# Reordering of the prologue: layer-norm roots, s1 and s2 score preparation, column mean, and the interleaving of the first adjacency chunks with the uv factors

A Trainium2 kernel in raw Bass, reviewed for correctness before it was run.

## The reference

~~~python
import numpy as np
import jax
import jax.numpy as jnp
def _softmax(x, axis=-1):
    return jax.nn.softmax(x, axis=axis)
def _gelu(x):
    return jax.nn.gelu(x, approximate=True)
def _silu(x):
    return jax.nn.silu(x)
def _sigmoid(x):
    return jax.nn.sigmoid(x)
def _layernorm(x, axis=-1, eps=1e-05):
    m = jnp.mean(x, axis=axis, keepdims=True)
    v = jnp.var(x, axis=axis, keepdims=True)
    return (x - m) / jnp.sqrt(v + eps)
def _scatter_add(tgt, idx, src, axis=0):
    return tgt.at[idx].add(src)
def _segment_sum(src, seg, n):
    return jax.ops.segment_sum(src, seg, n)
kernel_name = 'mk_adj_preln_d1_adj_r2_48ab88'
def setup_inputs(seed: int=0):
    np.random.seed(seed)
    _w = jnp.asarray
    def _rec_inputs():
        import jax
        import jax.numpy as jnp
        _gk = jax.random.key(seed)
        x = -0.0005207 + 1.001 * jax.random.normal(jax.random.fold_in(_gk, 1), (8192, 128), jnp.float32)
        _w = (1.0 + jnp.arange(8192, dtype=jnp.float32)) ** (-0.5)
        _w = _w / _w.mean()
        _pij = jnp.clip(0.00195312 * _w[:, None] * _w[None, :], 0.0, 1.0)
        _a = jax.random.uniform(jax.random.fold_in(_gk, 2), (8192, 8192)) < _pij
        adj = _a.astype(jnp.int32)
        return (x, adj)
    x, adj = _rec_inputs()
    def _L0_gnn_setup():
        import jax, jax.numpy as jnp
        import numpy as np
        ALPHA = 0.2
        NEG_INF = -9000000000000000.0
        key = jax.random.key(seed)
        k1, k2, k3, k4 = jax.random.split(key, 4)
        N, F_in, F_out = (4096, 128, 128)
        x = jax.random.normal(k1, (N, F_in), dtype=jnp.float32)
        adj = jax.random.randint(k2, (N, N), 0, 2, dtype=jnp.int32)
        W = jax.random.normal(k3, (F_in, F_out), dtype=jnp.float32) * (1.0 / np.sqrt(F_in))
        a = jax.random.normal(k4, (2 * F_out, 1), dtype=jnp.float32) * 0.05
        return {'x': x, 'adj': adj, 'W': W, 'a': a}
    _L0_gnn_all = _L0_gnn_setup()
    _L0_gnn_in = {k: v for k, v in _L0_gnn_all.items() if k in ('W', 'a')}
    del _L0_gnn_all
    return {'x': x, 'adj': adj, 'L0_gnn_W': _L0_gnn_in['W'], 'L0_gnn_a': _L0_gnn_in['a']}
def reference(x, adj, L0_gnn_W, L0_gnn_a):
    import jax
    import jax.numpy as jnp
    def _L0_gnn_ref(x, adj, W, a):
        import jax, jax.numpy as jnp
        import numpy as np
        ALPHA = 0.2
        NEG_INF = -9000000000000000.0
        h = x @ W
        F_out = h.shape[1]
        a1 = a[:F_out, 0]
        a2 = a[F_out:, 0]
        s1 = h @ a1
        s2 = h @ a2
        e = jax.nn.leaky_relu(s1[:, None] + s2[None, :], negative_slope=ALPHA)
        scores = jnp.where(adj > 0, e, NEG_INF)
        attention = jax.nn.softmax(scores, axis=1)
        h_prime = attention @ h
        return jax.nn.elu(h_prime)
    h = jnp.maximum(_layernorm(x, axis=-1), 0.0)
    x = x + _L0_gnn_ref(h, adj, L0_gnn_W, L0_gnn_a)
    return x
_drawn_inputs = setup_inputs
def setup_inputs(seed=0):
    import zlib
    import numpy as np
    out = dict(_drawn_inputs(seed))
    spreads = {}
    factors = {}
    for name, (base, spread) in spreads.items():
        noise = np.random.default_rng([zlib.crc32(name.encode()), seed]).standard_normal(out[name].shape)
        drawn = base * np.exp(spread * noise) if base else spread * noise
        out[name] = jnp.asarray(drawn.astype(out[name].dtype))
    for name, factor in factors.items():
        out[name] = (out[name] * factor).astype(out[name].dtype)
    return out
~~~

## The kernel before

This version passed the check below.

Parts that the change does not touch are left out, as marked.

~~~python
import concourse.bass as bass
from concourse import mybir
from contextlib import ExitStack
dt = mybir.dt
ALU = mybir.AluOpType
ACT = mybir.ActivationFunctionType
AX = mybir.AxisListType
RMAX = bass.bass_isa.ReduceOp.max
ALPHA = 0.2
EPS = 1e-5
PLUS, MINUS = 0x20, 0x10
NOEDGE = PLUS | MINUS
PLUS4, MINUS4 = PLUS * 0x01010101, MINUS * 0x01010101
MINUS_RESCALE = 4.0
FP16_TOP = 32768.0
def build(nc, x, adj, W, a, out):
    N, F = x.shape
    P = 128
    NB = N // P
    NQ = 4
    QC = N // NQ
    NH = 2
    CC = QC // NH
    NS = 4
    NT = CC // 128
    NK = 4
    NJ = NH * NT * NK
    NI = NB // 2
    CH = 2 * NH
    R = F + 1
    CW = CC // 4
    G = NJ // NK
    XP = 4
    GP = G // XP
# ... lines 35 to 40 left out
    with ctx:
        def sb(name, shape, d):
            return ctx.enter_context(nc.sbuf_tensor(name, shape, d))
        def bank(name):
            return ctx.enter_context(nc.psum_tensor(name, [P, 512], f32))
        def sem(name):
            return ctx.enter_context(nc.semaphore(name))
# ... lines 48 to 77 left out
        s1col = sb("s1col", [P, NB], f32)
        small = sb("small", [P, 12], f32)
        hn_t_high = sb("hn_t_high", [P, G // 2, NK * P], f32)
        bexp = sb("bexp", [P, 2, NJ], f32)
        bscaled = sb("bscaled", [P, 2, NJ], f32)
# ... lines 83 to 89 left out
        low_start = 3 * NJ // 4 * 4 * R
        hn_t_low = uv_flat[:, low_start:low_start + N].bitcast(f32).rearrange("p (m n) -> p m n", n=NK * P)
        hn_t = [hn_t_low[:, m, :] for m in range(G // 2)] + [hn_t_high[:, m, :] for m in range(G // 2)]
        uv32 = hn[:, :, :, :].rearrange("p (i w) k f -> p i w k f", w=2)
# ... lines 94 to 109 left out
        misc_ps = acc_minus[1]
        mean_ps = acc_minus[1][:, 0:F]
        x_landed = [sem(f"x_landed{i}") for i in range(XP)]
        w_landed = sem("w_landed")
        adj_landed = [sem(f"adj_landed{q}") for q in range(CH)]
# ... lines 115 to 125 left out
        turned = sem("turned")
        evac_dve = sem("evac_dve")
        evac_act = sem("evac_act")
        s1_mm = sem("s1_mm")
        s1_transposed = sem("s1_transposed")
        s1_spread_mm = sem("s1_spread_mm")
        s1bias_ready = sem("s1bias_ready")
        s1col_ready = sem("s1col_ready")
        minus_one = sem("minus_one")
        s2_mm = sem("s2_mm")
        s2_copied = sem("s2_copied")
        s2_step = sem("s2_step")
        s2max_ready = sem("s2max_ready")
        bexp_ready = sem("bexp_ready")
        aexp_ready = sem("aexp_ready")
        mean_step = sem("mean_step")
        mean_mm = sem("mean_mm")
        rstd_ready = sem("rstd_ready")
        s2_part = sem("s2_part")
        bscaled_ready = sem("bscaled_ready")
        den_ready = sem("den_ready")
        h_mm = sem("h_mm")
        uv32_ready = sem("uv32_ready")
        high_ready = sem("high_ready")
        low_pool = sem("low_pool")
        low_dve = sem("low_dve")
        noedge_dve = sem("noedge_dve")
        noedge_act = sem("noedge_act")
        signs_ready = sem("signs_ready")
        code_ready = sem("code_ready")
        code_turned = sem("code_turned")
        masks_ready = sem("masks_ready")
        chunk_summed = sem("chunk_summed")
        pair_factors = sem("pair_factors")
        plus_scaled = sem("plus_scaled")
        both_added = sem("both_added")
        sums_ready = sem("sums_ready")
# ... lines 163 to 167 left out
        FINISH_STEPS = 10
        S_ACT = 1
        S_DVE = NS - S_ACT
        block = ctx.enter_context(nc.Block())
        def parity(n, q):
            return q % 2 if isinstance(n, int) and n == 0 else q // NH
        def half(n, q):
            return q // 2 if isinstance(n, int) and n == 0 else q % NH
        def load_adj(eng, n, q, quarters):
            for g in quarters:
                eng.dma_start(raw_slot[q][32 * g:32 * g + 32, :, :],
                              adj_view[g, half(n, q), :, 2 * n + parity(n, q), :, :]).then_inc(adj_landed[q], 16)
        def load_x(eng, i, quarters):
            for g in quarters:
                eng.dma_start(x_sb[:, GP * i:GP * (i + 1), g, :], x_quarters[g, :, GP * i:GP * (i + 1), :])\
                    .then_inc(x_landed[i], 16)
        def by_set(group):
            return group.rearrange("f (k g b) -> f k g b", k=NK, g=NQ)
        def by_node(bank_):
            return bank_[:, :].rearrange("f (g b k) -> f k g b", g=NQ, k=NK)
        def by_quarter(row, i):
            return row.rearrange("p (g t) -> p g t", g=NQ)[:, :, NK * XP * i:NK * XP * (i + 1)]
        def lows_pool(gr):
            return gr + 1 + (gr + 1) // 2
        def lows_dve(gr):
            return gr // 2 + 1
        def low_part(eng, gr, w):
            lo = uv[:, NK * gr:NK * gr + NK, 2 * R * w + R:2 * R * w + R + F]
            hi = uv[:, NK * gr:NK * gr + NK, 2 * R * w:2 * R * w + F]
            return eng.tensor_tensor(lo, uv32[:, gr % 2, w, :, :], hi, ALU.subtract)
        @block.sync
        def _(sp):
            sp.dma_start(w_sb[:, :], W).then_inc(w_landed, 16)
            for i in range(2):
                sp.dma_start(a_sb[:, i:i + 1], a[i * F:(i + 1) * F, :]).then_inc(w_landed, 16)
            for i in range(XP):
                load_x(sp, i, range(NQ))
            for q in range(CH):
# ... lines 206 to 228 left out
        def _(pool):
# ... lines 230 to 237 left out
            for i in range(XP):
                gr = GP * i + GP - 1
                part = slice(NQ * gr, NQ * gr + NQ)
                def along(row):
                    return ln[:, row, part].rearrange("p (g o) -> p g o", o=1).to_broadcast([P, NQ, F])
                pool.wait_ge(rstd_ready, i + 1)
                if i:
# ... lines 245 to 248 left out
                pool.tensor_tensor(hn[:, gr % 4, :, :], hn[:, gr % 4, :, :], along(7), ALU.mult)\
                    .then_inc(hn_pool, 1)
            pool.wait_ge(s2_step, 1)
            pool.partition_all_reduce(small[:, 1:2], small[:, 0:1], P, RMAX).then_inc(s2max_ready, 1)
            for gr in range(G):
                for w in range(1 + gr % 2):
# ... lines 255 to 257 left out
        def _(act):
            def edge_bytes(n, q, load=None, first=False):
                c = CH * n + q
                slot = q % 2
                if load is not None:
                    act.wait_ge(noedge_dve, c - 1)
                    act.wait_ge(noedge_act, c - 1)
                    load_adj(act, *load, (2, 3))
                act.wait_ge(adj_landed[q], 64 * n + 64)
                if not first:
                    act.wait_ge(code_turned, c - 1)
                act.activation(noedge[:, slot, S_DVE * CC:].bitcast(dt.int8),
                               raw_slot[q][:, S_DVE:, :].rearrange("p s c -> p (s c)"),
                               ACT.Sign, scale=2.0, bias=small[:, 7:8]).then_inc(noedge_act, 1)
            def signs(n, q, groups):
                h, slot = half(n, q), q % 2
                for s in groups:
                    act.activation(code[:, slot, s * CC:(s + 1) * CC], s2row[:, h * CC:(h + 1) * CC],
                                   ACT.Sign, bias=s1bias_at(n, q, s)).then_inc(signs_ready, 1)
            def chunk(n, q, load=None):
                edge_bytes(n, q, load)
                signs(n, q, range(NS))
            def s1bias_at(n, q, s):
                b = 2 * n + parity(n, q)
                return s1bias[:, bass.ds(b, 1), s:s + 1].rearrange("p b s -> p (b s)")
            def scale_plus(pair, par):
                first = isinstance(pair, int) and pair == 0
                act.wait_ge(chunk_summed, CH * pair + (3 + par if first else NH * par + NH))
                act.wait_ge(pair_factors, pair + 1)
                act.activation(scaled_plus[:, par, :], acc_plus[par][:, 0:2 * R], ACT.Copy,
# ... lines 288 to 291 left out
            def elu_exponential(pair):
                act.wait_ge(finish_step, FINISH_STEPS * pair + 8)
                act.activation(yexp[:, :, :], ymin[:, :, :], ACT.Exp).then_inc(elu_exp, 1)
            def root(i):
                part = slice(i * NB // XP, (i + 1) * NB // XP)
                act.wait_ge(var_ready, i + 1)
                act.activation(ln[:, 2, part], ln[:, 1, part], ACT.Sqrt).then_inc(root_ready, 1)
            def normalise(gr):
                act.wait_ge(rstd_ready, gr // GP + 1)
                if gr >= 4:
                    act.wait_ge(turned, gr - 3)
                for g in range(NQ):
                    b = NQ * gr + g
                    ins = act.activation(hn[:, gr % 4, g, :], x_sb[:, gr, g, :], ACT.Identity,
                                         scale=ln[:, 7, b:b + 1], bias=ln[:, 3, b:b + 1])
                ins.then_inc(hn_act, 1)
            def evacuate(gr):
                act.wait_ge(turned, gr + 1)
                act.activation(by_set(hn_t[gr]), by_node(work[gr % 4]), ACT.Relu,
                               accum_out=colsum[:, gr:gr + 1]).then_inc(evac_act, 1)
            def s2_rows(i):
                act.wait_ge(s2_mm, i + 1)
                act.activation(s2row[:, 512 * i:512 * (i + 1)].rearrange("p (m b k) -> p m k b", k=NK, b=32),
                               s2_ps[i % 2][:, :].rearrange("p (m k b) -> p m k b", k=NK, b=32),
                               ACT.Copy).then_inc(s2_copied, 1)
            root(0)
            for gr in range(G):
                if gr % GP == GP - 1:
                    if gr // GP + 1 < XP:
                        root(gr // GP + 1)
                else:
                    normalise(gr)
                if gr == 3:
                    act.wait_ge(weights_step, 4)
                    act.activation(small[:, 3:4], small[:, 2:3], ACT.Sqrt, scale=float(F)).then_inc(bound_root, 1)
                if gr >= 2 and gr % 2:
                    evacuate(gr - 2)
                if gr in (9, 13):
                    s2_rows(gr // 4 - 2)
            act.wait_ge(minus_one, 1)
            edge_bytes(0, 0, first=True)
            evacuate(G - 1)
            s2_rows(2)
            act.wait_ge(s1bias_ready, 1)
            signs(0, 0, (0, 1))
            s2_rows(3)
            signs(0, 0, (2, 3))
            def high_parts(gr):
                for w in range(2):
                    act.wait_ge(uv32_ready, 2 * gr + w + 1)
                    act.activation(uv[:, NK * gr:NK * gr + NK, 2 * R * w:2 * R * w + F],
                                   uv32[:, gr % 2, w, :, :], ACT.Copy).then_inc(high_ready, 1)
            act.wait_ge(s2_step, 3)
            act.activation(bexp[:, 0, :], s2_turned[:, :, 0], ACT.Exp, bias=small[:, 4:5]).then_inc(bexp_ready, 1)
            act.activation(bexp[:, 1, :], s2_turned[:, :, 0], ACT.Exp, bias=small[:, 5:6],
                           scale=ALPHA).then_inc(bexp_ready, 1)
            high_parts(0)
            edge_bytes(0, 1, first=True)
            high_parts(1)
            signs(0, 1, (0, 1))
            high_parts(2)
            signs(0, 1, (2, 3))
            high_parts(3)
            high_parts(4)
            high_parts(5)
            edge_bytes(0, 2, load=(1, 0))
            signs(0, 2, (0,))
            high_parts(6)
            signs(0, 2, (1, 2, 3))
            high_parts(7)
            high_parts(8)
            edge_bytes(0, 3, load=(1, 1))
            signs(0, 3, (0,))
            high_parts(9)
            signs(0, 3, (1, 2))
            high_parts(10)
            signs(0, 3, (3,))
            act.wait_ge(s2_step, 6)
            act.activation(a_plus[:, :], zmax[:, 1, :], ACT.Exp).then_inc(aexp_ready, 1)
            act.activation(a_minus[:, :], zmax[:, 2, :], ACT.Exp).then_inc(aexp_ready, 1)
            high_parts(11)
            high_parts(12)
            edge_bytes(1, 0, load=(1, 2))
            signs(1, 0, (0,))
            high_parts(13)
            signs(1, 0, (1, 2))
            high_parts(14)
            signs(1, 0, (3,))
            high_parts(15)
            chunk(1, 1, load=(1, 3))
            fetch_factors(0)
            scale_plus(0, 0)
            scale_plus(0, 1)
            chunk(1, 2, load=(2, 0))
            chunk(1, 3, load=(2, 1))
            elu_exponential(0)
            def iteration(n, last=False):
                chunk(n, 0, load=(n, 2))
                fetch_factors(n - 1)
                scale_plus(n - 1, 0)
                chunk(n, 1, load=(n, 3))
                chunk(n, 2, load=None if last else (n + 1, 0))
                scale_plus(n - 1, 1)
                chunk(n, 3, load=None if last else (n + 1, 1))
                elu_exponential(n - 1)
            with act.Fori(2, NI - 1) as n:
                iteration(n)
            iteration(NI - 1, last=True)
            act.wait_ge(plus_scaled, NB - 2)
            fetch_factors(NI - 1)
# ... lines 402 to 405 left out
        def _(dve):
            dve.memset(ones[:, :], 1.0).then_inc(ones_ready, 1)
            dve.memset(small[:, 7:8], -1.0).then_inc(minus_one, 1)
            step = [0]
            def after(ins):
# ... lines 411 to 413 left out
            def variances(i):
                part = slice(i * NB // XP, (i + 1) * NB // XP)
                dve.wait_ge(x_landed[i], 16 * NQ)
                for b in range(i * NB // XP, (i + 1) * NB // XP):
                    ins = dve.bn_stats(stats[:, b, :], x_sb[:, b // NQ, b % NQ, :])
                after(ins)
                mean_e, m2_e = stats[:, part, 1], stats[:, part, 2]
                mean_o, m2_o = stats[:, part, 4], stats[:, part, 5]
                dve.tensor_tensor(ln[:, 3, part], mean_e, mean_o, ALU.add)
                dve.tensor_tensor(ln[:, 4, part], mean_e, mean_o, ALU.subtract)
                after(dve.tensor_tensor(ln[:, 5, part], m2_e, m2_o, ALU.add))
                dve.tensor_scalar(ln[:, 0, part], ln[:, 3, part], 0.5, None, ALU.mult)
                dve.tensor_scalar(ln[:, 5, part], ln[:, 5, part], 1.0 / F, EPS, ALU.mult, ALU.add)
                after(dve.tensor_tensor(ln[:, 6, part], ln[:, 4, part], ln[:, 4, part], ALU.mult))
                dve.scalar_tensor_tensor(ln[:, 1, part], ln[:, 6, part], 0.25, ln[:, 5, part],
                                         ALU.mult, ALU.add).then_inc(var_ready, 1)
            def inverse_roots(i):
                part = slice(i * NB // XP, (i + 1) * NB // XP)
                dve.wait_ge(root_ready, i + 1)
                after(dve.reciprocal(ln[:, 3, part], ln[:, 2, part]))
                after(dve.tensor_tensor(ln[:, 4, part], ln[:, 3, part], ln[:, 3, part], ALU.mult))
                after(dve.tensor_tensor(ln[:, 5, part], ln[:, 4, part], ln[:, 1, part], ALU.mult))
                after(dve.tensor_scalar(ln[:, 6, part], ln[:, 5, part], -0.5, 1.5, ALU.mult, ALU.add))
                after(dve.tensor_tensor(ln[:, 7, part], ln[:, 6, part], ln[:, 3, part], ALU.mult))
                dve.scalar_tensor_tensor(ln[:, 3, part], ln[:, 0, part], -1.0, ln[:, 7, part],
                                         ALU.mult, ALU.mult).then_inc(rstd_ready, 1)
            def evacuate(groups):
                for gr in groups:
                    dve.wait_ge(turned, gr + 1)
# ... lines 443 to 449 left out
            def weights_end():
# ... lines 451 to 454 left out
                                            ALU.mult)
                ins.then_inc(weights_step, 1)
                dve.reduce_max(small[:, 2:3], misc_ps[:, 256:256 + F], AX.X).then_inc(weights_step, 1)
            def bound():
                dve.wait_ge(bound_root, 1)
                dve.tensor_scalar(h_bound[:, :], small[:, 3:4], 1e-30, None, ALU.max).then_inc(weights_step, 1)
                dve.wait_ge(weights_step, 5)
                dve.reciprocal(small[:, 6:7], h_bound[:, :]).then_inc(weights_step, 1)
            def s1_turn(i):
                dve.wait_ge(s1_mm, i + 1)
                if i:
                    dve.wait_ge(s1_spread_mm, i)
                dve.transpose(s1_turned[:, :, :], s1_ps[:, :].rearrange("p (t a) -> p t a", a=32))\
                    .then_inc(s1_transposed, 1)
            def s1_copy(i):
                dve.wait_ge(s1_spread_mm, i + 1)
                dve.tensor_copy(by_quarter(s1bias[:, :, :].rearrange("p b s -> p (b s)"), i),
                                by_quarter(s1b_ps, i)).then_inc(s1bias_ready, 1)
            def s2_piece(i):
                dve.wait_ge(s2_copied, i + 1)
                if i == 0:
                    dve.wait_ge(hn_act, GP - 1)
                    dve.wait_ge(hn_pool, 1)
                part = s2row[:, 512 * i:512 * (i + 1)]
                dve.reduce_max(small[:, 8 + i:9 + i], part, AX.X).then_inc(s2_part, 1)
                dve.transpose(s2_turned[:, 16 * i:16 * (i + 1), :].rearrange("p (t k) a -> p t k a", k=NK),
                              part.rearrange("p (t b k) -> p t k b", b=32, k=NK)).then_inc(s2_part, 1)
            def denominators(h):
                sets = slice(NJ // NH * h, NJ // NH * (h + 1))
                for w in range(2):
                    dve.tensor_scalar(uv[:, sets, 2 * R * w + F], bexp[:, w, sets], FP16_TOP, None,
                                      ALU.mult).then_inc(den_ready, 1)
                dve.wait_ge(den_ready, 4 * h + 2)
                for w in range(2):
                    dve.scalar_tensor_tensor(uv[:, sets, 2 * R * w + R + F], bexp[:, w, sets], FP16_TOP,
                                             uv[:, sets, 2 * R * w + F], ALU.mult, ALU.subtract)\
                        .then_inc(den_ready, 1)
            def constants():
                dve.wait_ge(s1bias_ready, XP)
                for s in range(NS):
                    rows = slice(32 * s, 32 * s + 32)
                    ins = dve.tensor_copy(s1col[rows, :], s1bias[rows, :, s])
                ins.then_inc(s1col_ready, 1)
                dve.wait_ge(s1col_ready, 1)
                dve.tensor_scalar(zmax[:, 0, :], s1col[:, :], small[:, 1:2], None, ALU.add).then_inc(s2_step, 1)
                dve.wait_ge(s2_step, 4)
                dve.tensor_scalar(zmax[:, 1, :], zmax[:, 0, :], 1.0 - ALPHA, 0.0, ALU.mult, ALU.min)\
                    .then_inc(s2_step, 1)
                dve.tensor_scalar(zmax[:, 2, :], zmax[:, 0, :], ALPHA - 1.0, 0.0, ALU.mult, ALU.min)\
                    .then_inc(s2_step, 1)
            def edge_bytes(n, q, first=False):
                c = CH * n + q
                slot = q % 2
                dve.wait_ge(adj_landed[q], 64 * n + 64)
                if not first:
                    dve.wait_ge(code_ready, c - 1)
                dve.tensor_scalar(noedge[:, slot, 0:S_DVE * CC],
                                  raw_slot[q][:, 0:S_DVE, :].rearrange("p s c -> p (s c)"),
                                  0.0, float(NOEDGE), ALU.is_le, ALU.mult).then_inc(noedge_dve, 1)
            def codes(n, q):
                c = CH * n + q
                slot = q % 2
# ... lines 517 to 519 left out
                dve.scalar_tensor_tensor(code_words[slot], code_words[slot], MINUS4, noedge_words[slot],
                                         ALU.bitwise_xor, ALU.bitwise_or).then_inc(code_ready, 1)
            def masks(n, q, first=False):
                c = CH * n + q
                slot = q % 2
                dve.wait_ge(code_ready, c + 1)
                if not first:
                    dve.wait_ge(chunk_summed, c - 1)
                dve.transpose(minus[:, slot, :].rearrange("p (t s a) -> p s t a", s=NS, a=32),
# ... lines 529 to 535 left out
            def chunk(n, q):
                edge_bytes(n, q)
                codes(n, q)
                masks(n, q)
            def add_minus(b, par):
                dve.wait_ge(plus_scaled, b + 1)
# ... lines 542 to 546 left out
            def finish(pair):
# ... lines 548 to 557 left out
                for par in range(2):
                    dve.tensor_scalar(fallback[:, par, :], mean_h[:, :], empty[:, par:par + 1], None,
                                      ALU.mult).then_inc(finish_step, 1)
                dve.wait_ge(finish_step, base + 6)
# ... lines 562 to 567 left out
            def finish_elu(pair):
                base = FINISH_STEPS * pair
                dve.wait_ge(elu_exp, pair + 1)
                dve.tensor_scalar(yexp[:, :, :], yexp[:, :, :], -1.0, None, ALU.add).then_inc(finish_step, 1)
                dve.wait_ge(finish_step, base + 9)
                dve.scalar_tensor_tensor(elu1[:, :, :], y[:, :, :], 0.0, yexp[:, :, :],
                                         ALU.max, ALU.add).then_inc(finish_step, 1)
                dve.wait_ge(finish_step, base + 10)
                dve.wait_ge(xres_landed, 16 * pair + 16)
            def put_result(pair, first=False):
                if not first:
                    dve.wait_ge(result_stored, 16 * pair)
                dve.tensor_tensor(result[:, :, :], elu1[:, :, :], xres[:, :, :], ALU.add)\
                    .then_inc(result_ready, 1)
            variances(0)
            inverse_roots(0)
            weights()
            variances(1)
            weights_end()
            inverse_roots(1)
            evacuate((0,))
            bound()
            variances(2)
            evacuate((2,))
            inverse_roots(2)
            evacuate((4,))
            variances(3)
            evacuate((6,))
            inverse_roots(3)
            s1_turn(0)
            evacuate((8,))
            s1_copy(0)
            edge_bytes(0, 0, first=True)
            evacuate((10,))
            s1_turn(1)
            s2_piece(0)
            evacuate((12,))
            s1_copy(1)
            s2_piece(1)
            evacuate((14,))
            s1_turn(2)
            dve.wait_ge(evac_act, G // 2)
            dve.wait_ge(evac_dve, G // 2)
            dve.reduce_sum(colmean[:, :], colsum[:, :], AX.X).then_inc(mean_step, 1)
            s1_copy(2)
            s2_piece(2)
            s1_turn(3)
            s2_piece(3)
            dve.wait_ge(s2_part, 8)
            dve.reduce_max(small[:, 0:1], small[:, 8:12], AX.X).then_inc(s2_step, 1)
            s1_copy(3)
            dve.tensor_scalar(colmean_rep[:, :], ones[:, :], colmean[:, :], 1.0 / N,
                              ALU.mult, ALU.mult).then_inc(mean_step, 1)
            dve.wait_ge(s2max_ready, 1)
            dve.tensor_scalar(small[:, 4:5], small[:, 1:2], -1.0, None, ALU.mult).then_inc(s2_step, 1)
            dve.tensor_scalar(small[:, 5:6], small[:, 1:2], -ALPHA, None, ALU.mult).then_inc(s2_step, 1)
            codes(0, 0)
            dve.wait_ge(bexp_ready, 2)
            dve.wait_ge(weights_step, 6)
            for w in range(2):
                dve.tensor_scalar(bscaled[:, w, :], bexp[:, w, :], small[:, 6:7], FP16_TOP,
                                  ALU.mult, ALU.mult).then_inc(bscaled_ready, 1)
            dve.wait_ge(bscaled_ready, 2)
            def scaled_factors(gr):
                dve.wait_ge(h_mm, gr + 1)
                if gr >= 2:
                    dve.wait_ge(low_pool, lows_pool(gr - 2))
                    if gr % 2 == 0:
                        dve.wait_ge(low_dve, lows_dve(gr - 2))
                h4 = work[gr % 4][:, :].rearrange("p (k f) -> p k f", k=NK)
                for w in range(2):
                    factor = bscaled[:, w, NK * gr:NK * gr + NK].rearrange("p (k o) -> p k o", o=1)\
                        .to_broadcast([P, NK, F])
                    dve.tensor_tensor(uv32[:, gr % 2, w, :, :], h4, factor, ALU.mult).then_inc(uv32_ready, 1)
            def low(gr):
                dve.wait_ge(high_ready, 2 * gr + 2)
                low_part(dve, gr, 1).then_inc(low_dve, 1)
            scaled_factors(0)
            denominators(0)
            low(0)
            masks(0, 0, first=True)
            scaled_factors(1)
            scaled_factors(2)
            edge_bytes(0, 1, first=True)
            low(2)
            scaled_factors(3)
            dve.wait_ge(mean_mm, 1)
            dve.tensor_copy(mean_h[:, :], mean_ps).then_inc(mean_step, 1)
            codes(0, 1)
            scaled_factors(4)
            masks(0, 1, first=True)
            scaled_factors(5)
            low(4)
            constants()
            scaled_factors(6)
            edge_bytes(0, 2)
            low(6)
            scaled_factors(7)
            dve.wait_ge(h_mm, G // 2)
            denominators(1)
            codes(0, 2)
            scaled_factors(8)
            low(8)
            masks(0, 2)
            scaled_factors(9)
            edge_bytes(0, 3)
            scaled_factors(10)
            codes(0, 3)
            masks(0, 3)
            low(10)
            scaled_factors(11)
            scaled_factors(12)
            low(12)
            scaled_factors(13)
            edge_bytes(1, 0)
            scaled_factors(14)
            low(14)
            scaled_factors(15)
            codes(1, 0)
            dve.wait_ge(aexp_ready, 2)
            dve.tensor_scalar(a_minus[:, :], a_minus[:, :], MINUS_RESCALE, None, ALU.mult).then_inc(aexp_ready, 1)
            masks(1, 0)
            dve.wait_ge(aexp_ready, 3)
            add_minus(0, 0)
            add_minus(1, 1)
            def iteration(n, first=False):
                if not first:
                    chunk(n, 0)
                chunk(n, 1)
                if not first:
                    add_minus(2 * n - 1, 1)
                finish(n - 1)
                chunk(n, 2)
                chunk(n, 3)
                finish_elu(n - 1)
                put_result(n - 1, first=first)
                add_minus(2 * n, 0)
            iteration(1, first=True)
            with dve.Fori(2, NI) as n:
                iteration(n)
# ... lines 708 to 712 left out
        def _(pe):
# ... lines 714 to 716 left out
            pe.wait_ge(weights_step, 2)
            pe.matmul(misc_ps[:, 256:256 + F], ones[:, :], w_sq[:, :], start=True, stop=True)\
                .then_inc(pe_weights, 1)
            pe.matmul(misc_ps[:, 128:130], w_t[:, :], a_sb[:, :], start=True, stop=True).then_inc(pe_weights, 1)
            def evacuated(upto):
                if upto >= 1:
# ... lines 723 to 725 left out
            def scores_along(i):
                evacuated(4 * i + 4)
                if i >= 2:
                    pe.wait_ge(s2_copied, i - 1)
                part = hn_t_low if i < 2 else hn_t_high[:, :, :]
                view = part.rearrange("f m (k g b) -> f g (m k) b", k=NK, g=NQ)
                first = GP * NK * (i % 2)
                for g in range(NQ):
                    ins = pe.matmul(s2_ps[i % 2][32 * g:32 * g + 32, :], wa_rep[:, 1, :],
                                    view[:, g, first:first + GP * NK, :], start=True, stop=True)
                ins.then_inc(s2_mm, 1)
                if i:
                    pe.wait_ge(s1_transposed, i)
                view = part.rearrange("f m (k g b) -> f g m b k", k=NK, g=NQ)
                first = GP * (i % 2)
                for g in range(NQ):
                    ins = pe.matmul(s1_ps[32 * g:32 * g + 32, :], wa_rep[:, 0, :],
                                    view[:, g, first:first + GP, :, :], start=True, stop=True)
                ins.then_inc(s1_mm, 1)
            def s1_spread(i):
                pe.wait_ge(s1_transposed, i + 1)
                pe.wait_ge(ident_ready, 2 + NQ * NQ)
                for g in range(NQ):
                    ins = pe.matmul(by_quarter(s1b_ps, i)[:, g, :], sel[:, g, :, :].rearrange("p q a -> p (q a)"),
                                    s1_turned[:, :, 0], start=True, stop=True)
                ins.then_inc(s1_spread_mm, 1)
            def h_group(gr):
                if gr >= 4:
                    pe.wait_ge(uv32_ready, 2 * gr - 6)
                for k in range(NK):
                    ins = pe.matmul(work[gr % 4][:, P * k:P * (k + 1)], hn_t[gr][:, P * k:P * (k + 1)],
                                    w_sb[:, :], start=True, stop=True)
                ins.then_inc(h_mm, 1)
            for gr in range(G):
                if gr % GP == GP - 1:
                    pe.wait_ge(hn_pool, gr // GP + 1)
                else:
                    pe.wait_ge(hn_act, gr + 1 - gr // GP)
                evacuated(gr - 3)
                for k in range(NQ):
                    ins = pe.transpose(work[gr % 4][:, P * k:P * (k + 1)], hn[:, gr % 4, k, :], ident[:, :])
                ins.then_inc(turned, 1)
                if gr == GP + 2:
                    pe.wait_ge(weights_step, 4)
                if gr % GP == 2 and gr >= GP:
                    scores_along(gr // GP - 1)
                if gr % GP == 3 and gr >= GP:
                    s1_spread(gr // GP - 1)
            scores_along(XP - 1)
            for gr in range(4):
                h_group(gr)
            s1_spread(XP - 1)
            pe.wait_ge(mean_step, 2)
            pe.matmul(mean_ps, colmean_rep[:, :], w_sb[:, :], start=True, stop=True).then_inc(mean_mm, 1)
            plus8 = [plus[:, i, :].bitcast(dt.float8e4).rearrange("p (t i k) -> p t k i", t=NT, k=NK)
                     for i in range(2)]
            minus8 = [minus[:, i, :].bitcast(dt.float8e4).rearrange("p (t i k) -> p t k i", t=NT, k=NK)
                      for i in range(2)]
            def products(par, slot, gr):
                for k in range(NK):
                    j = NK * gr + k
                    ends = dict(start=(j == 0), stop=(j == NJ - 1))
                    pe.matmul(acc_plus[par][:, 0:2 * R], plus8[slot][:, gr % NT, k, :], uv[:, j, 0:2 * R], **ends)
                    ins = pe.matmul(acc_minus[par][:, 0:2 * R], minus8[slot][:, gr % NT, k, :],
                                    uv[:, j, 2 * R:4 * R], **ends)
                return ins
            def chunk(n, q):
                pe.wait_ge(masks_ready, 2 * CH * n + 2 * q + 2)
# ... lines 794 to 796 left out
                ins.then_inc(chunk_summed, 1)
            pe.wait_ge(s2_copied, XP)
            pe.wait_ge(s1bias_ready, XP)
            def first_products(par, gr):
                pe.wait_ge(low_pool, lows_pool(gr))
# ... lines 802 to 806 left out
                if gr % NT == NT - 1:
                    ins.then_inc(chunk_summed, 1)
            for first in range(0, G, NT):
                for gr in range(first, first + 4):
                    first_products(0, gr)
                    if gr + 4 < G:
                        h_group(gr + 4)
                if first == 0:
                    pe.wait_ge(mean_step, 3)
                for gr in range(first + 4, first + 8):
                    first_products(0, gr)
                    first_products(1, gr - 4)
                    if gr + 4 < G:
                        h_group(gr + 4)
                for gr in range(first + 4, first + 8):
                    first_products(1, gr)
            with pe.Fori(1, NI) as n:
# ... lines 824 to 827 left out
_INS = ['x', 'adj', 'L0_gnn_W', 'L0_gnn_a']
def kernel(**inputs):
# ... lines 830 to 834 left out
    for name in _INS:
        arr = _np.ascontiguousarray(inputs[name])
        arrays[f"in_{name}_dram"] = arr
        args.append(nc.dram_tensor(f"in_{name}_dram", arr.shape, mybir.dt.from_np(arr.dtype),
                                   kind="ExternalInput").ap())
    args.append(nc.dram_tensor("out_dram", tuple(inputs['x'].shape), dt.float32, kind="ExternalOutput").ap())
# ... lines 841 to 844 left out
~~~

## The change

The change shortens the start-up phase before the steady loop. Roots are taken earlier on ScalarE. The maximum of s2 is found before the last s1 copies and the last transposes, so that the Pool all-reduce begins sooner, and `s2_part` is split into `s2_maxima` and `s2_turned_parts` for this. The s1 spreads and copies move off the critical path, the first masks are built earlier, and ScalarE's high parts and signs are interleaved more finely with VectorE's factors.

~~~diff
--- before.py
+++ after.py
@@ -140,9 +140,10 @@
         aexp_ready = sem("aexp_ready")
         mean_step = sem("mean_step")
         mean_mm = sem("mean_mm")
         rstd_ready = sem("rstd_ready")
-        s2_part = sem("s2_part")
+        s2_maxima = sem("s2_maxima")
+        s2_turned_parts = sem("s2_turned_parts")
         bscaled_ready = sem("bscaled_ready")
         den_ready = sem("den_ready")
         h_mm = sem("h_mm")
         uv32_ready = sem("uv32_ready")
@@ -315,13 +316,12 @@
                                s2_ps[i % 2][:, :].rearrange("p (m k b) -> p m k b", k=NK, b=32),
                                ACT.Copy).then_inc(s2_copied, 1)
             root(0)
             for gr in range(G):
-                if gr % GP == GP - 1:
-                    if gr // GP + 1 < XP:
-                        root(gr // GP + 1)
-                else:
+                if gr % GP != GP - 1:
                     normalise(gr)
+                if gr % GP == 1 and gr // GP + 1 < XP:
+                    root(gr // GP + 1)
                 if gr == 3:
                     act.wait_ge(weights_step, 4)
                     act.activation(small[:, 3:4], small[:, 2:3], ACT.Sqrt, scale=float(F)).then_inc(bound_root, 1)
                 if gr >= 2 and gr % 2:
@@ -340,45 +340,48 @@
                 for w in range(2):
                     act.wait_ge(uv32_ready, 2 * gr + w + 1)
                     act.activation(uv[:, NK * gr:NK * gr + NK, 2 * R * w:2 * R * w + F],
                                    uv32[:, gr % 2, w, :, :], ACT.Copy).then_inc(high_ready, 1)
+            act.wait_ge(s2_turned_parts, XP)
             act.wait_ge(s2_step, 3)
             act.activation(bexp[:, 0, :], s2_turned[:, :, 0], ACT.Exp, bias=small[:, 4:5]).then_inc(bexp_ready, 1)
             act.activation(bexp[:, 1, :], s2_turned[:, :, 0], ACT.Exp, bias=small[:, 5:6],
                            scale=ALPHA).then_inc(bexp_ready, 1)
             high_parts(0)
             edge_bytes(0, 1, first=True)
             high_parts(1)
-            signs(0, 1, (0, 1))
+            signs(0, 1, (0,))
             high_parts(2)
-            signs(0, 1, (2, 3))
+            signs(0, 1, (1, 2))
             high_parts(3)
+            signs(0, 1, (3,))
             high_parts(4)
+            edge_bytes(0, 2, load=(1, 0))
             high_parts(5)
-            edge_bytes(0, 2, load=(1, 0))
             signs(0, 2, (0,))
             high_parts(6)
-            signs(0, 2, (1, 2, 3))
+            signs(0, 2, (1, 2))
             high_parts(7)
+            signs(0, 2, (3,))
             high_parts(8)
             edge_bytes(0, 3, load=(1, 1))
+            high_parts(9)
             signs(0, 3, (0,))
-            high_parts(9)
+            high_parts(10)
             signs(0, 3, (1, 2))
-            high_parts(10)
+            high_parts(11)
             signs(0, 3, (3,))
+            high_parts(12)
+            edge_bytes(1, 0, load=(1, 2))
+            high_parts(13)
+            signs(1, 0, (0,))
+            high_parts(14)
+            signs(1, 0, (1,))
+            high_parts(15)
+            signs(1, 0, (2, 3))
             act.wait_ge(s2_step, 6)
             act.activation(a_plus[:, :], zmax[:, 1, :], ACT.Exp).then_inc(aexp_ready, 1)
             act.activation(a_minus[:, :], zmax[:, 2, :], ACT.Exp).then_inc(aexp_ready, 1)
-            high_parts(11)
-            high_parts(12)
-            edge_bytes(1, 0, load=(1, 2))
-            signs(1, 0, (0,))
-            high_parts(13)
-            signs(1, 0, (1, 2))
-            high_parts(14)
-            signs(1, 0, (3,))
-            high_parts(15)
             chunk(1, 1, load=(1, 3))
             fetch_factors(0)
             scale_plus(0, 0)
             scale_plus(0, 1)
@@ -469,17 +472,18 @@
             def s1_copy(i):
                 dve.wait_ge(s1_spread_mm, i + 1)
                 dve.tensor_copy(by_quarter(s1bias[:, :, :].rearrange("p b s -> p (b s)"), i),
                                 by_quarter(s1b_ps, i)).then_inc(s1bias_ready, 1)
-            def s2_piece(i):
+            def s2_largest(i):
                 dve.wait_ge(s2_copied, i + 1)
+                dve.reduce_max(small[:, 8 + i:9 + i], s2row[:, 512 * i:512 * (i + 1)], AX.X).then_inc(s2_maxima, 1)
+            def s2_turn(i):
                 if i == 0:
                     dve.wait_ge(hn_act, GP - 1)
                     dve.wait_ge(hn_pool, 1)
-                part = s2row[:, 512 * i:512 * (i + 1)]
-                dve.reduce_max(small[:, 8 + i:9 + i], part, AX.X).then_inc(s2_part, 1)
                 dve.transpose(s2_turned[:, 16 * i:16 * (i + 1), :].rearrange("p (t k) a -> p t k a", k=NK),
-                              part.rearrange("p (t b k) -> p t k b", b=32, k=NK)).then_inc(s2_part, 1)
+                              s2row[:, 512 * i:512 * (i + 1)].rearrange("p (t b k) -> p t k b", b=32, k=NK))\
+                    .then_inc(s2_turned_parts, 1)
             def denominators(h):
                 sets = slice(NJ // NH * h, NJ // NH * (h + 1))
                 for w in range(2):
                     dve.tensor_scalar(uv[:, sets, 2 * R * w + F], bexp[:, w, sets], FP16_TOP, None,
@@ -583,46 +587,54 @@
             inverse_roots(0)
             weights()
             variances(1)
             weights_end()
+            evacuate((0,))
             inverse_roots(1)
-            evacuate((0,))
             bound()
             variances(2)
             evacuate((2,))
             inverse_roots(2)
             evacuate((4,))
             variances(3)
+            inverse_roots(3)
             evacuate((6,))
-            inverse_roots(3)
             s1_turn(0)
+            edge_bytes(0, 0, first=True)
             evacuate((8,))
+            s2_largest(0)
+            s2_turn(0)
             s1_copy(0)
-            edge_bytes(0, 0, first=True)
             evacuate((10,))
             s1_turn(1)
-            s2_piece(0)
+            s2_largest(1)
+            s2_turn(1)
             evacuate((12,))
             s1_copy(1)
-            s2_piece(1)
+            edge_bytes(0, 1, first=True)
             evacuate((14,))
             s1_turn(2)
+            s2_largest(2)
+            s2_turn(2)
+            s2_largest(3)
+            dve.wait_ge(s2_maxima, XP)
+            dve.reduce_max(small[:, 0:1], small[:, 8:12], AX.X).then_inc(s2_step, 1)
+            s2_turn(3)
+            s1_turn(3)
             dve.wait_ge(evac_act, G // 2)
             dve.wait_ge(evac_dve, G // 2)
             dve.reduce_sum(colmean[:, :], colsum[:, :], AX.X).then_inc(mean_step, 1)
-            s1_copy(2)
-            s2_piece(2)
-            s1_turn(3)
-            s2_piece(3)
-            dve.wait_ge(s2_part, 8)
-            dve.reduce_max(small[:, 0:1], small[:, 8:12], AX.X).then_inc(s2_step, 1)
-            s1_copy(3)
+            dve.wait_ge(mean_step, 1)
             dve.tensor_scalar(colmean_rep[:, :], ones[:, :], colmean[:, :], 1.0 / N,
                               ALU.mult, ALU.mult).then_inc(mean_step, 1)
+            dve.wait_ge(s2_turned_parts, XP)
             dve.wait_ge(s2max_ready, 1)
             dve.tensor_scalar(small[:, 4:5], small[:, 1:2], -1.0, None, ALU.mult).then_inc(s2_step, 1)
             dve.tensor_scalar(small[:, 5:6], small[:, 1:2], -ALPHA, None, ALU.mult).then_inc(s2_step, 1)
+            s1_copy(2)
+            s1_copy(3)
             codes(0, 0)
+            masks(0, 0, first=True)
             dve.wait_ge(bexp_ready, 2)
             dve.wait_ge(weights_step, 6)
             for w in range(2):
                 dve.tensor_scalar(bscaled[:, w, :], bexp[:, w, :], small[:, 6:7], FP16_TOP,
@@ -644,50 +656,48 @@
                 low_part(dve, gr, 1).then_inc(low_dve, 1)
             scaled_factors(0)
             denominators(0)
             low(0)
-            masks(0, 0, first=True)
             scaled_factors(1)
             scaled_factors(2)
-            edge_bytes(0, 1, first=True)
+            dve.wait_ge(mean_mm, 1)
+            dve.tensor_copy(mean_h[:, :], mean_ps).then_inc(mean_step, 1)
             low(2)
             scaled_factors(3)
-            dve.wait_ge(mean_mm, 1)
-            dve.tensor_copy(mean_h[:, :], mean_ps).then_inc(mean_step, 1)
             codes(0, 1)
             scaled_factors(4)
             masks(0, 1, first=True)
+            low(4)
             scaled_factors(5)
-            low(4)
+            edge_bytes(0, 2)
+            scaled_factors(6)
+            low(6)
             constants()
-            scaled_factors(6)
-            edge_bytes(0, 2)
-            low(6)
             scaled_factors(7)
             dve.wait_ge(h_mm, G // 2)
             denominators(1)
             codes(0, 2)
             scaled_factors(8)
             low(8)
+            scaled_factors(9)
             masks(0, 2)
-            scaled_factors(9)
             edge_bytes(0, 3)
             scaled_factors(10)
-            codes(0, 3)
-            masks(0, 3)
             low(10)
             scaled_factors(11)
+            codes(0, 3)
             scaled_factors(12)
+            masks(0, 3)
             low(12)
             scaled_factors(13)
             edge_bytes(1, 0)
             scaled_factors(14)
             low(14)
             scaled_factors(15)
             codes(1, 0)
+            masks(1, 0)
             dve.wait_ge(aexp_ready, 2)
             dve.tensor_scalar(a_minus[:, :], a_minus[:, :], MINUS_RESCALE, None, ALU.mult).then_inc(aexp_ready, 1)
-            masks(1, 0)
             dve.wait_ge(aexp_ready, 3)
             add_minus(0, 0)
             add_minus(1, 1)
             def iteration(n, first=False):
@@ -768,11 +778,12 @@
                 if gr == GP + 2:
                     pe.wait_ge(weights_step, 4)
                 if gr % GP == 2 and gr >= GP:
                     scores_along(gr // GP - 1)
-                if gr % GP == 3 and gr >= GP:
-                    s1_spread(gr // GP - 1)
+                if gr % GP == 0 and gr >= 2 * GP:
+                    s1_spread(gr // GP - 2)
             scores_along(XP - 1)
+            s1_spread(XP - 2)
             for gr in range(4):
                 h_group(gr)
             s1_spread(XP - 1)
             pe.wait_ge(mean_step, 2)
~~~

## The check

The check is the build for the chip, then a run in the instruction-level simulator with its race detector on. The run must end, and the outputs must be finite and agree with the reference within bounds. The ways it can end:

A. it passes
B. a data race: two accesses to the same memory (SBUF, PSUM or DRAM) that nothing orders, a PSUM bank conflict among them
C. a semaphore race: a wait that different increments can meet, or an increment or clear that is not ordered with a wait and can change what the wait sees
D. deadlock or hang: instructions wait on each other for ever, whether the build finds the cycle, the simulator stops, or the run times out
E. NaN or inf turns up in an output or on the way
F. wrong values: finite, but they differ from the reference by more than the check allows
G. a read of memory that was never written or still holds another tile's data, or an access out of bounds
H. the build refuses the kernel: no space, an operand or instruction that the hardware rules do not allow, or a check of the builder such as low-precision accumulation
I. the chip stops the program with an error

## The review, before the run

Numbers used: G = 16, GP = XP = 4, NJ = 64, CH = 4.

**Deadlock.** The new orders were walked on PE, ACT, DVE and Pool.
- `root(3)` now follows `normalise(9)`, which needs `turned >= 6`. That needs only evacuations 0 and 1, so `inverse_roots(3)` before `evacuate((6,))` is safe.
- `s1_spread(0)` and `s1_spread(1)` now run after groups 8 and 12. They need `s1_transposed` 1 and 2, which DVE gives before it waits in `s1_copy(0)` and `s1_copy(1)`.
- `s2_largest(3)` needs `s2_rows(3)`, which needs `scores_along(3)` to reach `s2_mm` 4. That needs evacuation 14, already done.
- `s1_turn(3)` needs `s1_spread_mm >= 3`. PE now issues `s1_spread(2)` after `scores_along(3)`, with `s1_transposed` 3 available.
- `codes(0, 3)` needs `high_parts(11)` on ACT, and `scaled_factors(11)` now precedes it.
- `masks(0, 2)` needs `chunk_summed >= 1`, which PE reaches without later DVE work. `masks(1, 0)` needs 3, reached through `low(14)` and `high_parts(15)`.
- No cycle was found in the visible code.

**Semaphore counts.** `s2_maxima` and `s2_turned_parts` each receive four DVE increments against waits for `XP`. `s2_step` 1 to 6 and `mean_step` 1 to 3 keep their order. Each is incremented by one engine.

**RAW on VectorE.** `colmean` is now guarded by `dve.wait_ge(mean_step, 1)`. The four maxima are guarded by `s2_maxima`. `bexp` waits for all transposes and for `s2_step` 3.

**Buffers.**
- Noedge slot 0 is rewritten only after `code_ready` 1 on DVE and `code_turned` 1 on ACT.
- `scaled_factors(gr)` still follows `low(gr - 2)` for every even gr.
- `uv` rows under `hn_t_low` are rewritten only after `h_mm` 8.
- ACT reads `s1bias` only for blocks 0 to 3 early on, which `s1_copy(0)` covers.

**PSUM bank of s1b_ps: least trusted.** Four `work` banks and four accumulator banks fill PSUM. `s2_ps` (two banks) and `s1_ps` use full 512-column outputs, so `s1b_ps` must share `acc_minus[1]` with `misc_ps` and `mean_ps`.

Before the change, every `s1_copy(i)` preceded `s1_turn(i + 1)` on DVE. PE could therefore not write piece i + 1 into the bank until piece i had been read. `s1_copy(3)` also preceded the `mean_step` 2 increment that releases the mean matmul.

Now DVE runs `s1_turn(3)`, raises `mean_step` to 2, waits for Pool's maximum, and only then runs `s1_copy(2)` and `s1_copy(3)`.
- Apart from `ident_ready`, PE's `s1_spread(3)` waits only for `s1_transposed >= 4`, from `s1_turn(3)`. It writes the bank while `s1_copy(2)` may read it.
- The mean matmul waits only for `mean_step` 2. It directly follows `s1_spread(3)`, whose `s1_spread_mm` 4 also releases `s1_copy(3)`.
- `pe.wait_ge(s1bias_ready, XP)` comes after both, so it orders neither.

The columns are disjoint, so the bytes are intact. The Trainium skill's PSUM page says that accesses by two engines to one bank and quadrant collide even at disjoint columns. Nothing orders these pairs.

**Second doubt: `a_plus` on ACT.** The `a_plus` Exp used to precede `high_parts(11)`. The later wait for `uv32_ready` 27 proved it complete, through Pool's lows. Now only the `a_minus` Exp and `chunk(1, 1)` stand before `fetch_factors(0)`. The chunk's waits (`noedge_act` 4, `noedge_dve` 4, `code_turned` 4, `adj_landed[1]` 128) all predate the Exp. If `fetch_factors` reads `a_plus` with no `aexp_ready` wait of its own (its body is hidden), that is an unordered read after write.

**Numerics.** The arithmetic is unchanged; only the order moves.

Chances: A 0.29, B 0.60, C 0.02, D 0.04, E 0.01, F 0.01, G 0.01, H 0.01, I 0.01.

Forecast: B.

## The result

The version failed with a data race.

~~~text
PsumBankConflict: PSUM bank conflict (core 0): DVE READ(acc_minus0) and the earlier PE WRITE(acc_minus0) both use PSUM bank 2, partitions 0-31, and nothing orders them: the earlier instruction is PE instruction #131 and engine DVE is only synchronized with PE instructions through #111. Two engines may not access one 2048-byte PSUM bank within the same 32-partition quadrant at the same time, reads included and whether or not their bytes overlap (here partitions 0-127 on PE and 0-127 on DVE): the bank is one single-ported RAM per partition and the hardware does not arbitrate. On trn2 the NEFF runs to completion and NRT reports TRAINIUM_NC_ERROR_TYPE_PSUM_COLLISION (NRT_EXEC_COMPLETED_WITH_ERR, code 1004), a colliding read can return corrupted data and a colliding Activation or DVE write is mostly dropped; measured for every pairing of a PE write, an Activation read or write and a DVE read or write in one block, clean across quadrants and across banks. Order the two with a semaphore wait, or put them on different banks. (neuron-cc's scheduler fences such pairs, in a pass concourse does not run; Tile serializes the accesses to each PSUM bank.)
Prior Instruction I-1659 :  PE Matmult out=[dt.float32@acc_minus0_set+240:[[512, 128], [1, 16]]] in=[dt.float32@uv_set+11744:[[16512, 128], [32, 16]], dt.float32@uv_set+10720:[[16512, 128], [1, 128]]] start_tensor_calc=True stop_tensor_calc=True tile_size=(128, 128) tile_position=(0, 0)  update:S[s1_spread_mm]++1
Current Instruction I-1025 : DVE TensorCopy wait:S[s1_spread_mm]>=3 out=[dt.float32@s1bias_set+32:[[256, 128], [64, 4], [1, 16]]] in=[dt.float32@acc_minus0_set+32:[[512, 128], [64, 4], [1, 16]]]  update:S[s1bias_ready]++1
~~~

## The repair

A later version passed the same check. Against the failing version:

~~~diff
--- before.py
+++ after.py
@@ -376,18 +376,19 @@
             signs(1, 0, (0,))
             high_parts(14)
             signs(1, 0, (1,))
             high_parts(15)
             signs(1, 0, (2, 3))
             act.wait_ge(s2_step, 6)
             act.activation(a_plus[:, :], zmax[:, 1, :], ACT.Exp).then_inc(aexp_ready, 1)
             act.activation(a_minus[:, :], zmax[:, 2, :], ACT.Exp).then_inc(aexp_ready, 1)
             chunk(1, 1, load=(1, 3))
+            act.wait_ge(aexp_ready, 1)
             fetch_factors(0)
             scale_plus(0, 0)
             scale_plus(0, 1)
             chunk(1, 2, load=(2, 0))
             chunk(1, 3, load=(2, 1))
             elu_exponential(0)
             def iteration(n, last=False):
                 chunk(n, 0, load=(n, 2))
                 fetch_factors(n - 1)
@@ -748,18 +749,20 @@
                     pe.wait_ge(s1_transposed, i)
                 view = part.rearrange("f m (k g b) -> f g m b k", k=NK, g=NQ)
                 first = GP * (i % 2)
                 for g in range(NQ):
                     ins = pe.matmul(s1_ps[32 * g:32 * g + 32, :], wa_rep[:, 0, :],
                                     view[:, g, first:first + GP, :, :], start=True, stop=True)
                 ins.then_inc(s1_mm, 1)
             def s1_spread(i):
                 pe.wait_ge(s1_transposed, i + 1)
+                if i:
+                    pe.wait_ge(s1bias_ready, i)
                 pe.wait_ge(ident_ready, 2 + NQ * NQ)
                 for g in range(NQ):
                     ins = pe.matmul(by_quarter(s1b_ps, i)[:, g, :], sel[:, g, :, :].rearrange("p q a -> p (q a)"),
                                     s1_turned[:, :, 0], start=True, stop=True)
                 ins.then_inc(s1_spread_mm, 1)
             def h_group(gr):
                 if gr >= 4:
                     pe.wait_ge(uv32_ready, 2 * gr - 6)
                 for k in range(NK):
@@ -776,21 +779,21 @@
                     ins = pe.transpose(work[gr % 4][:, P * k:P * (k + 1)], hn[:, gr % 4, k, :], ident[:, :])
                 ins.then_inc(turned, 1)
                 if gr == GP + 2:
                     pe.wait_ge(weights_step, 4)
                 if gr % GP == 2 and gr >= GP:
                     scores_along(gr // GP - 1)
                 if gr % GP == 0 and gr >= 2 * GP:
                     s1_spread(gr // GP - 2)
             scores_along(XP - 1)
-            s1_spread(XP - 2)
             for gr in range(4):
                 h_group(gr)
+            s1_spread(XP - 2)
             s1_spread(XP - 1)
             pe.wait_ge(mean_step, 2)
             pe.matmul(mean_ps, colmean_rep[:, :], w_sb[:, :], start=True, stop=True).then_inc(mean_mm, 1)
             plus8 = [plus[:, i, :].bitcast(dt.float8e4).rearrange("p (t i k) -> p t k i", t=NT, k=NK)
                      for i in range(2)]
             minus8 = [minus[:, i, :].bitcast(dt.float8e4).rearrange("p (t i k) -> p t k i", t=NT, k=NK)
                       for i in range(2)]
             def products(par, slot, gr):
                 for k in range(NK):
~~~

## Which parts matter

Each of these was run through the same check:

- only the part of the repair at lines 385 to 385 (from `fetch_factors(0)`) of the failing version: failed with a data race, as before
- only the part of the repair at lines 757 to 757 (from `pe.wait_ge(ident_ready, 2 + NQ * NQ)`) of the failing version: failed with a data race ("RaceCondition: Single-core race (core 0) / READ(a_plus) without proper synchronization with prior op WRITE(a_plus) which is Activation instruction #131, but this READ is only synchronized with Activation instructions through #125. / Prior Instruction I-510 : ACT Activation wait:S[s2_step]>=6 out=[dt.float32@a_plus_set:[[64, 128], [1, 64]]] in=[dt.float32@zmax_set+64:[[192, 128], [1, 64]], 0, 1, 0] func=ActivationFunctionType.Exp  update:S[aexp_ready]++1")
- only the part of the repair at lines 785 to 788 (from `s1_spread(XP - 2)`) of the failing version: failed with a data race, as before
- the repair without its part at lines 385 to 385 (from `fetch_factors(0)`) of the failing version: failed with a data race ("RaceCondition: Single-core race (core 0) / READ(a_plus) without proper synchronization with prior op WRITE(a_plus) which is Activation instruction #131, but this READ is only synchronized with Activation instructions through #125. / Prior Instruction I-510 : ACT Activation wait:S[s2_step]>=6 out=[dt.float32@a_plus_set:[[64, 128], [1, 64]]] in=[dt.float32@zmax_set+64:[[192, 128], [1, 64]], 0, 1, 0] func=ActivationFunctionType.Exp  update:S[aexp_ready]++1")
- the repair without its part at lines 757 to 757 (from `pe.wait_ge(ident_ready, 2 + NQ * NQ)`) of the failing version: failed with a data race, as before
- the repair without its part at lines 785 to 788 (from `s1_spread(XP - 2)`) of the failing version: passed the check

## Why

**The fault that stopped the check.** The change moves `s1_copy(2)` behind `s1_turn(3)` on VectorE and leaves PE's `s1_spread` waiting only on `pe.wait_ge(s1_transposed, i + 1)` and the constants.

The tool's offsets name the two instructions. `by_quarter(row, i)` views the row as 4 quarters of 64 columns and starts at column 16·i of each.
- The PE write at `acc_minus0_set+240` is 3·64 + 16·3, the last matmul of `s1_spread(3)`.
- The VectorE read at `acc_minus0_set+32` is 16·2, with `wait:S[s1_spread_mm]>=3`, so it is `s1_copy(2)`.

Both are in one bank and all four quadrants, in disjoint columns.

The counts agree. At `s1_copy(2)` VectorE knows PE no further than `s1_spread_mm` 3, the last matmul of `s1_spread(2)`. After that, up to and including the named write, come `h_group(0)` to `h_group(3)` with 16 matmuls and the 4 of `s1_spread(3)`. That gives 111 + 20 = 131.

Before the change, VectorE ran `s1_copy(2)`, then `s1_turn(3)`. `s1_transposed` 4 therefore came after the read. Now `s1_turn(3)` comes first. VectorE then goes on to `dve.wait_ge(s2max_ready, 1)`, and PE may write meanwhile. The pairs for i = 1 and 2 stay ordered, because `s1_copy(0)` and `s1_copy(1)` still precede `s1_turn(1)` and `s1_turn(2)`.

**A second fault behind it.** With only the PE wait added, the check fails on `READ(a_plus)`. The Exp that writes `a_plus` is Activation #131, and the reader is synchronized through #125.

Counting back from the Exp gives two signs, the two copies of `high_parts(15)`, one sign, and then #125, the second copy of `high_parts(14)`. ACT knows that copy is done because `high_parts(15)` waits on `scaled_factors(15)`. That follows `low(14)`, which waits for `high_ready` 30.

In the old order the Exp stood before `high_parts(11)`, so later waits of this kind also covered it. Moved behind the last `high_parts`, it has no such cover.

**The repair.**
- `pe.wait_ge(s1bias_ready, i)` under `if i:` makes `s1_spread(3)` wait for `s1_copy(2)`. It adds the missing order and is a cure. The repair without it failed as before.
- `act.wait_ge(aexp_ready, 1)` before `fetch_factors(0)` waits on the increment carried by the `a_plus` Exp. It is also a cure. The repair without it failed on `a_plus`; alone it left the failure as before.
- Moving `s1_spread(XP - 2)` behind the `h_group` loop removes neither fault. The repair without it passed; alone it failed as before.

The two waits together are therefore enough to pass the check, and neither can be left out of this repair.

**Not settled.** The body of `fetch_factors` is left out and the message as printed omits the reading instruction. That `fetch_factors(0)` is the reader is inferred from where the wait cures it; the runs show only that the reader is ordered behind that wait. Whether the two bank accesses overlapped in time is not shown; the checker objects to missing order.

## On a chip

The bank conflict can do harm: the Trainium skill's PSUM page says unsynchronised access by two engines to one bank and quadrant, even at disjoint columns, raises `PSUM_COLLISION` (status 1004) and can give wrong data on the read, which here would corrupt `s1bias`, if the two overlap in time. For the `a_plus` race nothing shown settles the harm: the Vector engine page measured stale same-engine reads between two consecutive instructions, while here several ACT instructions stand between the Exp and `fetch_factors(0)`.

## The review in hindsight

The forecast was right, and so was its first pair. The deciding step compared the VectorE order before and after, and saw that PE's `s1_spread(3)` "waits only for `s1_transposed >= 4`, from `s1_turn(3)`. It writes the bank while `s1_copy(2)` may read it." The tool named exactly those two instructions.

One real flaw is the bank. The review stated that `s1b_ps` "must share `acc_minus[1]` with `misc_ps` and `mean_ps`". That was an inference by elimination, put as certain; the definition of `s1b_ps` is left out. The tool shows `acc_minus0`.

The second claimed conflict, the mean matmul against `s1_copy(3)`, therefore does not exist. The passing repair puts no order between that pair either. The fault found did not depend on which bank it was, since all pieces of `s1b_ps` share one row.

The doubt about `a_plus` was also right, worded as conditional on the hidden body of `fetch_factors`. The run with only the PE wait added confirmed it.

## What to carry to other kernels

When instructions are reordered, list for each moved one which waits its old position provided to others, because an order carried by a neighbour's semaphore can vanish without any wait being deleted. For a PSUM bank filled piece by piece, check that the write of piece i + 1 and another engine's read of piece i in the same quadrant are ordered, even where the columns are disjoint. Check a same-engine read after write too: an instruction moved behind the last cross-engine round trip may need a wait on its own semaphore. After the first race is explained, keep looking, since a second may be hidden behind it.
